# A change to a kernel

A Trainium2 kernel in raw Bass. Each change is traced through the code before it is run; then its result is given, and at the end why.

## The inputs

The reference program's inputs, by name, type and shape:

~~~text
L0_attn_a_x: float32 [8, 256, 128]
L0_attn_a_in_proj_w: float32 [4, 512, 128]
L0_attn_a_conv_w: float32 [4, 256, 4]
L0_attn_a_conv_b: float32 [4, 256]
L0_attn_a_x_proj_w: float32 [4, 40, 256]
L0_attn_a_dt_proj_w: float32 [4, 256, 8]
L0_attn_a_dt_proj_b: float32 [4, 256]
L0_attn_a_A_log: float32 [4, 256, 16]
L0_attn_a_D: float32 [4, 256]
L0_attn_a_out_proj_w: float32 [4, 128, 256]
L0_attn_b_w_qkv: float32 [384, 128]
L0_attn_b_b_qkv: float32 [384]
L0_attn_b_w_proj: float32 [128, 128]
L0_attn_b_b_proj: float32 [128]
L0_attn_b_pos_independent: float32 [32, 2]
L0_ffn_w_gate: float32 [352, 128]
L0_ffn_w_up: float32 [352, 128]
L0_ffn_w_down: float32 [128, 352]
~~~

## The kernel

This version passes the check below. Parts that the changes do not touch are left out, as marked.

~~~python
from contextlib import ExitStack
import numpy as np
import concourse.bass as bass
from concourse import mybir
P = 128
F32 = mybir.dt.float32
BF16 = mybir.dt.bfloat16
U32 = mybir.dt.uint32
ALU = mybir.AluOpType
ACT = mybir.ActivationFunctionType
AX = mybir.AxisListType.X
BATCH, SEQ, DIM = 8, 256, 128
# ... lines 13 to 15 left out
INNER = 2 * DIM
HALVES = INNER // P
BANK = 512
# ... lines 19 to 25 left out
CHUNKS = TILES // CH_TILES
# ... lines 27 to 30 left out
HEADS, HD = 16, 8
# ... lines 32 to 52 left out
class Core:
    def __init__(self, nc, ctx):
# ... lines 55 to 57 left out
        self.ident = self.sb("ident", [P, P])
# ... lines 59 to 64 left out
        self.wgT = self.sb("wgT", [P, FTILES * P])
# ... lines 66 to 68 left out
        self.acc = ctx.enter_context(nc.psum_tensor("acc", [P, 4 * BANK], F32))
    def sb(self, name, shape, dt=F32, ctx=None):
        return (ctx or self.ctx).enter_context(self.nc.sbuf_tensor(name, shape, dt))
    def sem(self, name):
        return self.ctx.enter_context(self.nc.semaphore(name))
# ... lines 74 to 77 left out
        self.core = core
# ... lines 79 to 103 left out
NPAIR = DEPTH * PAIRS
SUBS = 16
SG = 4
NSUB = NPAIR * SUBS
# ... lines 108 to 116 left out
        self.banks, self.s_u, self.s_delta = banks, s_u, s_delta
# ... lines 118 to 148 left out
    def bank(self, kind, n):
        at = self.nth[kind, n] % 2
        return self.banks[:, at * BANK:(at + 1) * BANK]
# ... lines 152 to 157 left out
    def wait_read(self, eng, kind, n):
        if kind[:2] == "dt":
            eng.wait_ge(self.s_delta, 2 * n + int(kind[2:]) + 1)
        elif kind[:4] == "conv":
            eng.wait_ge(self.s_u, 2 * n + int(kind[4:]) + 1)
        else:
            eng.wait_ge(*self.reader[kind, n])
def mamba_stage(core, x, w_xi, w_z, w_xp, w_dt, w_out, chan, ident_in, c_rows, diag_rows, w_ffn, norm):
    nc, ident = core.nc, core.ident
    inj = core.acc[:, :].rearrange("p (b n) -> p b n", b=2)
    y = core.ring[:, 0:2 * BANK]
    core.minus_step = core.sb("minus_step", [P, 1])
    with ExitStack() as stage:
# ... lines 171 to 175 left out
        wxi = sb("wxi", [P, 2, INNER])
        diag_cw = sb("diag_cw", [P, 2, HALVES, CONV, HALF])
        wz = sb("wz", [P, 2, INNER])
        wx = sb("wx", [P, 2, HALVES, XP_COLS])
        wd = sb("wd", [P, 2, INNER])
# ... lines 181 to 190 left out
        du_t = sb("du_t", [P, 2, 2, 2 * INNER])
# ... lines 192 to 202 left out
        def place(name, shape):
# ... lines 204 to 207 left out
        core.stage = "ffn_weights"
        ffn_weights = Weights(core, place, core.stage, w_ffn)
# ... lines 210 to 225 left out
        s_inj, s_dec, s_scan = sem("injected"), sem("decayed"), sem("scanned")
# ... lines 227 to 232 left out
        def tiles(p):
# ... lines 234 to 242 left out
        with nc.Block(no_gpsimd_drain=True) as block:
            @block.sync
            def _(sp):
                def weights(la):
                    b = la % 2
                    sp.dma_start(wxi[:, b, :], w_xi[la]).then_inc(s_wxi, 16)
# ... lines 249 to 268 left out
                def b_store(n):
# ... lines 270 to 278 left out
                    (row, _), (block, _), (one, _) = z.ap
# ... lines 280 to 292 left out
                sp.dma_start(core.resid[:, tiles(0), :], x_t[:, tiles(0), :]).then_inc(s_x[0], 16)
                sp.dma_start(ident[:, :], ident_in).then_inc(s_const, 16)
                weights(0)
                sp.dma_start(core.resid[:, tiles(1), :], x_t[:, tiles(1), :]).then_inc(s_x[1], 16)
                for p in range(2, PAIRS):
                    sp.dma_start(core.resid[:, tiles(p), :], x_t[:, tiles(p), :]).then_inc(s_x[p], 16)
# ... lines 299 to 308 left out
                for n in range(NPAIR):
# ... lines 310 to 320 left out
                    if n % PAIRS == 0 and lay(n) + 1 < DEPTH:
                        if n:
                            ring.wait_filled(sp, "out", n - 1)
                        weights(lay(n) + 1)
            @block.tensor
            def _(t):
                def first_turn(p):
                    t.wait_ge(s_norm, p + 1)
                    for i in range(4):
                        last = nc.tensor.transpose(core.acc[:, p * BANK + i * P:p * BANK + (i + 1) * P], core.normed[:, 4 * p + i, :], ident[:, :])
                    last.then_inc(s_turn, 1)
                def second_xi():
                    t.wait_ge(s_cur1, PAIRS - 1)
                    for h in range(HALVES):
                        nc.tensor.matmul(core.acc[:, (2 + h) * BANK:(3 + h) * BANK], wxi[:, 0, h * P:(h + 1) * P], cur[:, seqs(1), :],
                                         start=True, stop=True).then_inc(s_xi1, 1)
                def xi(n, h):
# ... lines 338 to 344 left out
                    nc.tensor.matmul(ring.bank(kind, n), wxi[:, b, h * P:(h + 1) * P], cur[:, seqs(n % PAIRS), :],
# ... lines 346 to 380 left out
                def bt(n):
                    for e in range(2):
# ... lines 383 to 385 left out
                        for q in range(2):
                            last = nc.tensor.transpose(ring.bank(f"bt{e}", n)[:, q * STATE:(q + 1) * STATE], bc[at, n % 2, q * P:(q + 1) * P],
                                                       ident[at, at])
# ... lines 389 to 400 left out
                def dut(n, e):
# ... lines 402 to 404 left out
                    for q in range(2):
                        for h in range(HALVES):
                            at = q * INNER + h * P
                            last = nc.tensor.transpose(ring.bank(kind, n)[:, at:at + P], du[:, h, e, q * P:(q + 1) * P], ident[:, :])
# ... lines 409 to 426 left out
                def inject(K):
                    if K >= NSUB:
                        return
                    n, (g, h, e) = K // SUBS, sub(K % SUBS)
                    need(t, s_scan, K - 1)
# ... lines 432 to 441 left out
                    for q in range(2):
                        for j in range(2):
                            rows = slice(j * HALF, (j + 1) * HALF)
                            at = j * BANK + q * HALF * SG
                            for m in range(2):
                                chans = q * INNER + h * P + m * HALF
# ... lines 448 to 463 left out
                def add_states(H, parts=range(2)):
                    e = H % 2
                    for part in parts:
                        if part == 0:
                            t.wait_ge(s_prod, 2 * H + 2)
                        for s in (2 * part, 2 * part + 1):
                            for i in range(2):
                                rows = slice(i * HALF, (i + 1) * HALF)
                                at = slice(i * BANK + e * SEQ, i * BANK + (e + 1) * SEQ)
                                for h in range(HALVES):
                                    last = nc.tensor.matmul(y[h * HALF:(h + 1) * HALF, at], ident[rows, rows], prod[rows, H % PRODS, h, s, :],
# ... lines 475 to 490 left out
                inject(0)
                inject(1)
                dut(0, 1)
                for n in range(NPAIR):
                    more, H = n + 1 < NPAIR, n * HSUMS
                    for k in range(SUBS):
                        inject(n * SUBS + k + 2)
                        if n == 0 and k == 0:
                            conv(1, range(CONV))
                        if k == 0 and n:
                            add_states(H - 2)
                        if k == 1 and n:
                            add_states(H - 1, [0])
                        if k == 2 and more:
                            xp(n + 1)
                        if k == 3 and more:
                            bt(n + 1)
                        if k == 3 and n:
                            add_states(H - 1, [1])
                        if k == 4:
                            if more:
                                dt(n + 1)
                            skip(n)
                            add_states(H, [0])
                        if k == 5:
                            add_states(H, [1])
                            add_states(H + 1, [0])
                        if k == 6:
                            add_states(H + 1, [1])
                            add_states(H + 2, [0])
                        if k == 7:
                            add_states(H + 2, [1])
                        if k == 8 and n:
                            out(n - 1)
                        if k == 8:
                            add_states(H + 3, [0])
                        if k == 8 and n == 0:
                            z(0, 0)
                            z(0, 1)
                        if k == 9 and more:
                            z(n + 1, 0)
                            z(n + 1, 1)
                        if not more and k in (9, 10, 11):
                            turn_weights(k - 9)
                        if k == 10:
                            add_states(H + 3, [1])
                        if k == 11:
                            if more:
                                dut(n + 1, 0)
                                dut(n + 1, 1)
                            add_states(H + 4, [0])
                        if k == 12:
                            if n + 2 < NPAIR:
                                xi(n + 2, 0)
                                xi(n + 2, 1)
                            add_states(H + 4, [1])
                        if k == 13:
                            add_states(H + 5)
                        if k in (14, 15) and n + 2 < NPAIR:
                            conv(n + 2, range(2 * (k - 14), 2 * (k - 13)))
                        if k == 15 and not more:
                            add_states(H + 6)
                add_states(NPAIR * HSUMS - 1)
                out(NPAIR - 1)
            @block.scalar
            def _(a):
                def first_norm(p):
                    a.wait_ge(s_mom, p + 1)
                    nc.scalar.activation(core.lnvar[:, tiles(p)], core.meanvar[:, tiles(p), 1], ACT.Ln, bias=core.eps[:, :]).then_inc(s_log0, 1)
                    a.wait_ge(s_log0, p + 1)
                    nc.scalar.activation(core.rstd[:, tiles(p)], core.lnvar[:, tiles(p)], ACT.Exp, scale=-0.5).then_inc(s_rstd, 1)
                def first_copy():
                    a.wait_ge(s_turn, 1)
                    src = core.acc[:, 0:BANK].rearrange("p (b t) -> p b t", b=2)
                    nc.scalar.activation(cur[:, seqs(0), :], src, ACT.Copy).then_inc(s_cur0, 1)
                def a_rates(la):
                    b = la % 2
                    a.wait_ge(s_chan, 16 * (la + 1))
                    nc.scalar.activation(a_exp[:, :, :], ch[:, b, :, ALOG:], ACT.Exp).then_inc(s_aexp, 1)
                    a.wait_ge(s_aexp, la + 1)
                    nc.scalar.activation(a_neg[:, b], a_exp[:, :, :], ACT.Copy, scale=-1.0).then_inc(s_aneg, 1)
                def read_xi(n):
                    for h in range(HALVES):
                        kind = f"xi{h}"
                        if h == 0 and n == 2:
                            a.wait_ge(s_conv1, 2)
                        if h == 0 and n > 2:
                            ring.wait_filled(a, "conv1", n - 1)
                        ring.wait_filled(a, kind, n)
                        src = ring.bank(kind, n).rearrange("p (b t) -> p b t", b=2)
                        nc.scalar.activation(xpad[:, h, :, CONV - 1:], src, ACT.Copy).then_inc(ring.s_act, 1)
                def silu_u(n):
                    for h in range(HALVES):
                        if h == 0:
                            need(a, s_skip, n - 1)
                            need(a, s_du, 2 * (n - 1))
                        if n == 1:
                            a.wait_ge(s_conv1, h + 1)
                        else:
                            ring.wait_filled(a, f"conv{h}", n)
                        src = y[:, h * BANK:(h + 1) * BANK] if n == 1 else ring.bank(f"conv{h}", n)
                        nc.scalar.activation(u[:, n % 2, h, :], src, ACT.Silu, bias=ch[:, lay(n) % 2, h, CB:CB + 1]).then_inc(s_u, 1)
                def silu_gate(n):
                    ring.wait_read(a, "z1", n)
                    nc.scalar.activation(gate[:, n % 2], gate[:, n % 2], ACT.Silu).then_inc(s_gate, 1)
                def read_weights(m):
                    kind = ("gate", "up", "down")[m]
                    ring.wait_filled(a, kind, NPAIR - 1)
                    ffn_weights.scalar(a, m, ring.bank(kind, NPAIR - 1)).then_inc(ring.s_act, 1)
                def read_xp(n):
                    if n >= 2:
                        a.wait_ge(s_scr, 64 * (n - 1))
                    ring.wait_filled(a, "xp", n)
                    src = ring.bank("xp", n)[:, 0:SEQ].rearrange("p (j q r) -> p j q r", j=2, q=2)
                    nc.scalar.activation(in_time(bc[:, n % 2, :]), src, ACT.Identity, bias=ident_pair[:, RANK:RANK + 1]).then_inc(ring.s_act, 1)
                def read_bt(n):
                    if n >= 2:
                        a.wait_ge(s_diag_rows, 32 * (n - 1))
                    for e in range(2):
                        ring.wait_filled(a, f"bt{e}", n)
                        dst = b_t[:, n % 2].rearrange("p (g a) s -> p g a s", g=SG)[:, :, 2 * e:2 * e + 2, :].rearrange("p g q s -> p q g s")
                        src = ring.bank(f"bt{e}", n)[:, 0:2 * STATE].rearrange("p (q g s) -> p q g s", q=2, s=SG)
                        nc.scalar.activation(dst, src, ACT.Copy).then_inc(ring.s_act, 1)
                def magnitude(n, e):
                    ring.wait_filled(a, f"dt{e}", n)
                    need(a, s_delta, 2 * n - 1 + e)
# ... lines 617 to 644 left out
                def decays(K):
                    if K >= NSUB:
# ... lines 647 to 652 left out
                    need(a, s_scan, K - DECAYS + 1)
# ... lines 654 to 724 left out
            def _(v):
# ... lines 726 to 746 left out
                def first_copy(p):
                    v.wait_ge(s_turn, p + 1)
                    src = core.acc[:, p * BANK:(p + 1) * BANK].rearrange("p (b t) -> p b t", b=2)
# ... lines 750 to 770 left out
                def second_pad():
                    ring.wait_filled(v, "conv1", 0)
                    for h in range(HALVES):
                        v.wait_ge(s_xi1, h + 1)
                        src = core.acc[:, (2 + h) * BANK:(3 + h) * BANK].rearrange("p (b t) -> p b t", b=2)
                        nc.vector.tensor_copy(xpad[:, h, :, CONV - 1:], src).then_inc(s_xpad1, 1)
                def scans(K):
# ... lines 778 to 784 left out
                    last.then_inc(s_scan, 1)
# ... lines 786 to 792 left out
                def add_out(n):
                    ring.wait_filled(v, "out", n)
                    at = core.resid[:, tiles(n % PAIRS), :].rearrange("p t d -> p (t d)")
# ... lines 796 to 799 left out
                nc.vector.tensor_tensor(ident_pair[:, :], ident[:, 0:HALF], ident[:, HALF:P], ALU.add).then_inc(s_mask, 1)
# ... lines 801 to 837 left out
            def _(p):
# ... lines 839 to 865 left out
                def products(K):
                    n, (g, h, e) = K // SUBS, sub(K % SUBS)
                    p.wait_ge(s_scan, K + 1)
# ... lines 869 to 891 left out
class Norm:
    def __init__(self, core, tag):
        self.core = core
        self.offset = core.sb(f"{tag}_offset", [P, TILES])
        self.s_stats, self.s_mom, self.s_log, self.s_rstd, self.s_off, self.s_norm = (
            core.sem(f"{tag}_{n}") for n in ("stats", "moments", "logvar", "rstd", "offset", "normed"))
    def tiles(self, c):
        return slice(c * CH_TILES, (c + 1) * CH_TILES)
    def vector_moments(self, v, c):
        nc, core = self.core.nc, self.core
# ... lines 902 to 908 left out
    def scalar_rstd(self, a, c):
        nc, core, at = self.core.nc, self.core, self.tiles(c)
# ... lines 911 to 915 left out
        nc, core = self.core.nc, self.core
# ... lines 917 to 922 left out
    def vector_offset(self, v, c):
        core, at = self.core, self.tiles(c)
# ... lines 925 to 929 left out
        nc, core = self.core.nc, self.core
# ... lines 931 to 936 left out
class Rounder:
    def __init__(self, core, sb, tag, blocks, depth=2):
        self.core, self.blocks, self.depth = core, blocks, depth
# ... lines 940 to 944 left out
        self.s_scales = core.steps(f"{core.stage}_{tag}_scales", "max scale inverse below")
        self.s_normal = core.sem(f"{core.stage}_{tag}_normalised")
        self.s_exponent = core.sem(f"{core.stage}_{tag}_exponent")
        self.s_step = core.sem(f"{core.stage}_{tag}_step")
        self.s_round = core.steps(f"{core.stage}_{tag}_rounds", "shifted rounded")
        self.s_dequant = core.sem(f"{core.stage}_{tag}_dequantised")
# ... lines 951 to 982 left out
    def vector_round(self, v, c):
        nc, i = self.core.nc, c % self.depth
        value, step = self.value[:, i, :], self.step[:, i, :]
        v.wait_ge(self.s_step, c + 1)
        nc.vector.scalar_tensor_tensor(value, step, HALF_STEP, value, ALU.add, ALU.add).then_inc(self.s_round.sem, 1)
        self.s_round.wait(v, "shifted", c)
        nc.vector.scalar_tensor_tensor(value, value, HALF_STEP, step, ALU.subtract, ALU.subtract).then_inc(self.s_round.sem, 1)
    def pool_dequant(self, p, dst, c):
        i = c % self.depth
        self.s_round.wait(p, "rounded", c)
        self.core.nc.gpsimd.tensor_tensor(dst, self.blocked(self.value[:, i, :]), self.spread(self.scale[:, i, :]),
                                          ALU.mult).then_inc(self.s_dequant, 1)
class Inputs:
    def __init__(self, core, sb, norm):
        self.core, self.norm = core, norm
        self.q = Rounder(core, sb, "x", CH // BLK)
        self.xq = sb("xq", [P, CHUNKS, CH])
        self.normed = core.normed[:, :, :].rearrange("p t (b k) -> p (t b) k", k=BLK)
    def blocks(self, c):
        return self.normed[:, c * (CH // BLK):(c + 1) * (CH // BLK), :]
    def vector_scales(self, v, c):
        v.wait_ge(self.norm.s_norm, c + 1)
        self.q.vector_scales(v, self.blocks(c), c)
    def pool_normal(self, p, c):
        p.wait_ge(self.norm.s_norm, c + 1)
        self.q.pool_normal(p, self.blocks(c), c)
    def pool_dequant(self, p, c):
        self.q.pool_dequant(p, self.q.blocked(self.xq[:, c, :]), c)
class Weights:
    def __init__(self, core, sb, tag, w_ffn):
        self.core, self.w_ffn = core, w_ffn
        self.raw = sb("raw", [P, WCOLS])
        self.deq = sb("deq", [P, WCOLS])
        self.s_raw = core.sem(f"{tag}_weights_loaded")
        self.quant = Rounder(core, sb, "w", WCOLS // BLK, 1)
        self.blocks = self.quant.blocked(self.raw[:, :])
    def load(self, sp):
        sp.dma_start(self.raw[:, :], self.w_ffn).then_inc(self.s_raw, 16)
    def vector_scales(self, v):
        v.wait_ge(self.s_raw, 16)
        self.quant.vector_scales(v, self.blocks, 0)
    def pool_normal(self, p):
        p.wait_ge(self.s_raw, 16)
        self.quant.pool_normal(p, self.blocks, 0)
    def pool_dequant(self, p):
        self.quant.pool_dequant(p, self.quant.blocked(self.deq[:, :]), 0)
    def tensor(self, t, m, bank):
        nc, ident, deq = self.core.nc, self.core.ident, self.deq
        if m == 0:
            t.wait_ge(self.quant.s_dequant, 1)
        for j in range(FTILES):
            at = (m * FTILES + j) * P
            rows, cols = (P, P) if m < 2 else (FK[j], FK[j])
            last = nc.tensor.transpose(bank[0:rows, j * P:(j + 1) * P], deq[:, at:at + cols], ident[:, :])
        return last
    def scalar(self, a, m, bank):
        nc, core = self.core.nc, self.core
        if m < 2:
            return nc.scalar.activation((core.wgT, core.wuT)[m][:, :], bank[:, 0:FTILES * P], ACT.Copy)
# ... lines 1042 to 1047 stand in the diff
    with ExitStack() as stage:
        def sb(name, shape, dt=F32):
            return core.sb(f"{tag}_{name}", shape, dt, stage)
        early = CHUNKS - 1 if inputs else 0
        x = inputs or Inputs(core, sb, norm)
        xqT = sb("xqT", [P, 2, CH])
        silu = sb("silu", [P, 2, FFN])
        h = sb("h", [P, 2, HCOLS])
        hq = sb("hq", [P, 2, HCOLS])
        hqT = sb("hqT", [P, 2, FTILES, 2 * P])
        s_xT, s_gu, s_hT, s_down = (core.sem(f"{tag}_{n}") for n in ("x_transposed", "gate_up", "h_transposed", "down"))
        s_xTc, s_silu, s_hTc = (core.sem(f"{tag}_{n}") for n in ("x_copied", "silu_ready", "h_copied"))
        s_h, s_add, s_out = (core.sem(f"{tag}_{n}") for n in ("h_ready", "added", "stored"))
        qh = Rounder(core, sb, "h", HCOLS // BLK, 4)
        def bank(t, n):
            return t[:, n * BANK:(n + 1) * BANK]
        gate_bank = [bank(ring, 1), bank(ring, 2)]
        up_bank = [bank(ring, 3), bank(acc, 0)]
# ... lines 1066 to 1071 stand in the diff
                if attention:
                    attention.load(sp)
                if out is not None:
                    to = out.rearrange("b (c p) d -> p (b c) d", p=P)
                    ends = [2, 4, 6, 7, 8]
                    for i, (first, end) in enumerate(zip([0] + ends, ends)):
                        sp.wait_ge(s_add, end)
                        at = slice(2 * first, 2 * end)
                        sp.dma_start(to[:, at, :], core.resid[:, at, :]).then_inc(s_out, 16)
                    sp.wait_ge(s_out, 16 * len(ends))
            @block.vector
            def _(v):
                def hidden(k):
                    need(v, qh.s_normal, k - 1)
                    for i in range(2):
                        n = 2 * k + i
                        v.wait_ge(s_silu, n + 1)
                        nc.vector.tensor_tensor(h[:, k % 2, i * FFN:(i + 1) * FFN], silu[:, i, :], up_bank[i][:, 0:FFN],
                                                ALU.mult).then_inc(s_h, 1)
                    v.wait_ge(s_h, 2 * (k + 1))
                    qh.vector_scales(v, qh.blocked(h[:, k % 2, :]), k)
                def add(k):
                    v.wait_ge(s_down, k + 1)
                    at = resid_flat[:, k * 2 * P:(k + 1) * 2 * P]
                    nc.vector.tensor_tensor(at, at, down_bank[k % 2], ALU.add).then_inc(s_add, 1)
                if early:
                    norm.vector_moments(v, 3)
                    norm.vector_offset(v, 3)
                    x.vector_scales(v, 3)
                else:
                    x.vector_scales(v, 0)
                    norm.vector_moments(v, 3)
                    x.q.vector_exponent(v, 0)
                    norm.vector_offset(v, 3)
                    x.vector_scales(v, 1)
                    x.q.vector_round(v, 0)
                    x.q.vector_exponent(v, 1)
                    x.vector_scales(v, 2)
                    x.q.vector_round(v, 1)
                for k in range(HSTEPS + 3):
                    if k < HSTEPS:
                        hidden(k)
                    if k == 1 and not early:
                        x.vector_scales(v, 3)
                    if 1 <= k <= HSTEPS:
                        qh.vector_exponent(v, k - 1)
                    if k in (0, 2) and k // 2 + 2 >= early:
                        x.q.vector_exponent(v, k // 2 + 2)
                    if 2 <= k <= HSTEPS + 1:
                        qh.vector_round(v, k - 2)
                    if k in (1, 3) and k // 2 + 2 >= early:
                        x.q.vector_round(v, k // 2 + 2)
                    if attention and k == HSTEPS + 2:
                        attention.norm.vector_normalise(v, 0)
                    if k >= 5:
                        add(k - 5)
                    if attention and k == HSTEPS + 1:
                        v.wait_ge(s_add, 2)
                        attention.norm.vector_moments(v, 0)
# ... lines 1131 to 1140 left out
            @block.gpsimd
            def _(p):
                def h_normal(k):
                    qh.pool_normal(p, qh.blocked(h[:, k % 2, :]), k)
                def h_dequant(k):
                    need(p, s_hT, k - 1)
                    qh.pool_dequant(p, qh.blocked(hq[:, k % 2, :]), k)
                if early:
                    x.pool_normal(p, 3)
                else:
                    x.pool_normal(p, 0)
                    x.pool_dequant(p, 0)
                    x.pool_normal(p, 1)
                    x.pool_dequant(p, 1)
                    x.pool_normal(p, 2)
                for k in range(1, HSTEPS + 3):
                    if 3 <= k < HSTEPS:
                        qh.s_round.wait(p, "rounded", k - 3)
                    if k <= HSTEPS:
                        h_normal(k - 1)
                    if k >= 3:
                        h_dequant(k - 3)
                    if k in (2, 4) and k // 2 + 1 >= early:
                        x.pool_dequant(p, k // 2 + 1)
                    if k == 2 and not early:
                        x.pool_normal(p, 3)
            @block.tensor
            def _(t):
                def turn_x(c):
                    t.wait_ge(x.q.s_dequant, c + 1)
                    need(t, s_xTc, c)
                    for i in range(CH_TILES):
                        last = nc.tensor.transpose(ring[:, i * P:(i + 1) * P], x.xq[:, c, i * P:(i + 1) * P], ident[:, :])
                    last.then_inc(s_xT, 1)
                def gate_up(k):
                    c = k // 2
                    t.wait_ge(s_xTc, c + 1)
                    for i in range(2):
                        n = 2 * k + i
                        need(t, s_silu, n - 1)
                        at = xqT[:, c % 2, (n % CH_TILES) * P:(n % CH_TILES + 1) * P]
                        nc.tensor.matmul(gate_bank[i][:, 0:FFN], at, core.wgT[:, 0:FFN], start=True, stop=True)
                        need(t, s_h, n - 1)
                        nc.tensor.matmul(up_bank[i][:, 0:FFN], at, core.wuT[:, 0:FFN], start=True, stop=True).then_inc(s_gu, 1)
                def turn_h(k):
                    t.wait_ge(qh.s_dequant, k + 1)
                    need(t, s_hTc, k)
                    for i in range(2):
                        for j in range(FTILES):
                            at = i * FFN + j * P
                            last = nc.tensor.transpose(hT_bank[j][0:FK[j], i * P:(i + 1) * P], hq[:, k % 2, at:at + FK[j]], ident[:, :])
                    last.then_inc(s_hT, 1)
                def down(k):
                    t.wait_ge(s_hTc, k + 1)
                    need(t, s_add, k - 1)
                    if k == 1:
                        t.wait_ge(s_xTc, CHUNKS)
                    for i in range(2):
                        for j in range(FTILES):
# ... lines 1200 to 1209 stand in the diff
                        turn_x(k // 2 + 1)
                    if k >= 3:
# ... lines 1212 to 1217 stand in the diff
                down(HSTEPS - 1)
                if attention:
                    attention.wait(t)
                    t.wait_ge(s_silu, 2 * HSTEPS)
                    t.wait_ge(s_xTc, CHUNKS)
                    attention.tensor_strips(t, 0)
                    t.wait_ge(s_add, HSTEPS)
                    attention.tensor_strips(t, 1)
            @block.scalar
            def _(a):
                def copy_x(c):
                    a.wait_ge(s_xT, c + 1)
                    need(a, s_gu, (c - 1) * CH_TILES)
                    nc.scalar.activation(xqT[:, c % 2, :], ring[:, 0:CH], ACT.Copy).then_inc(s_xTc, 1)
                def gate(k):
                    for i in range(2):
                        n = 2 * k + i
                        a.wait_ge(s_gu, n + 1)
                        need(a, s_h, n - 1)
                        nc.scalar.activation(silu[:, i, :], gate_bank[i][:, 0:FFN], ACT.Silu).then_inc(s_silu, 1)
                def copy_h(k):
                    a.wait_ge(s_hT, k + 1)
                    need(a, s_down, k - 1)
                    nc.scalar.activation(hqT[:, k % 2, 0:2, :], bank(acc, 1).rearrange("p (j n) -> p j n", j=2), ACT.Copy)
                    nc.scalar.activation(hqT[0:FK[2], k % 2, 2, :], hT_bank[2][0:FK[2], :], ACT.Copy).then_inc(s_hTc, 1)
                if early:
                    copy_x(0)
                    norm.scalar_rstd(a, 3)
                    norm.scalar_normalise(a, 3)
                    nc.scalar.preload_act_table_set(SILU)
                else:
                    norm.scalar_rstd(a, 3)
                    x.q.scalar_step(a, 0)
                    norm.scalar_normalise(a, 3)
                    nc.scalar.preload_act_table_set(SILU)
                    copy_x(0)
                    x.q.scalar_step(a, 1)
                gate(0)
                copy_x(1)
                for k in range(HSTEPS + 3):
                    if 1 <= k <= HSTEPS:
                        qh.scalar_step(a, k - 1)
                    if k in (0, 2) and k // 2 + 2 >= early:
                        x.q.scalar_step(a, k // 2 + 2)
                    if k + 1 < HSTEPS:
                        gate(k + 1)
                    if k in (2, 4):
                        copy_x(k // 2 + 1)
                    if attention and k == HSTEPS + 2:
                        attention.norm.scalar_rstd(a, 0)
                    if k >= 3:
                        copy_h(k - 3)
                    if attention and k == HSTEPS:
                        nc.scalar.preload_act_table_set(EXP_LOG)
                if attention:
                    attention.scalar_copy(a)
                    attention.norm.scalar_rstd(a, 1)
UNITS = BATCH * HEADS // 2
GROUPS = UNITS // 2
CH_BATCH = CH // SEQ
MAX_ROW = 2 * HD
S_LEAD, PV_LAG, TURN_LAG, OUT_LAG = 3, 3, 4, 12
EARLY = 2
FIRST_DENSE = {-3: "x", -1: "q", 1: "k", 2: "v"}
ITERATIONS = range(-S_LEAD, UNITS + 6)
class Banks:
    def __init__(self, core):
        ring, acc = core.ring, core.acc
        self.space = {"s0": ring[:, 0:2 * BANK], "s1": ring[:, 2 * BANK:4 * BANK], "t0": acc[:, 0:BANK], "t1": acc[:, BANK:2 * BANK],
                      "v": acc[:, 2 * BANK:3 * BANK], "a": acc[:, 3 * BANK:4 * BANK]}
# ... lines 1288 to 1302 left out
    def bank(self, kind, n):
        return self.space[self.at[kind, n][0]]
# ... lines 1305 to 1314 left out
    def wait_read(self, eng, kind, n):
        name, nth = self.at[kind, n]
        eng.wait_ge(self.s_read[name], nth + 1)
def iteration(u):
# ... lines 1319 to 1322 left out
    piece("s", u + S_LEAD, UNITS)
    piece("t0", u, UNITS)
    piece("t1", u, UNITS)
# ... lines 1326 to 1342 left out
class AttentionTiles:
    LOADS = 7 + 4 * STRIPS
    def __init__(self, core, w_qkv, w_p, b_qk, b_v, b_p, pos_q, pos_k, w_strip, b_strip, mask_in):
        self.wqkv = core.sb("att_wqkv", [P, 3, DIM])
# ... lines 1347 to 1355 left out
        self.core, self.banks, self.norm = core, Banks(core), Norm(core, "att")
        self.s_load = core.sem("att_loaded")
        self.plain = [(self.wqkv[:, :, :], w_qkv), (self.wstrip[:, :, :, :], w_strip), (self.wp[:, :], w_p), (self.bqk[:, :], b_qk),
# ... lines 1359 to 1374 left out
    def tensor_turn(self, t):
        t.wait_ge(self.norm.s_norm, 1)
        for i in range(CH_TILES):
            last = self.core.nc.tensor.transpose(self.banks.bank("x", 0)[:, i * P:(i + 1) * P], self.core.normed[:, i, :], self.core.ident[:, :])
# ... lines 1379 to 1383 left out
        nc, banks = self.core.nc, self.banks
# ... lines 1385 to 1394 left out
        nc, banks, qk = self.core.nc, self.banks, self.qk
# ... lines 1396 to 1401 left out
def attention_stage(core, tiles, x):
    nc, ident = core.nc, core.ident
    qk, xT, banks, norm = tiles.qk, tiles.xT, tiles.banks, tiles.norm
    with ExitStack() as stage:
# ... lines 1406 to 1432 left out
        def score_bank(u):
            return banks.bank("s", u).rearrange("p (h n) -> p h n", h=2)
        def diagonal(ap):
            return ap.rearrange("p h (c n) -> p h c n", n=P)[:, :, 0::2, :]
        with nc.Block(no_gpsimd_drain=True) as block:
            @block.sync
            def _(sp):
# ... lines 1440 to 1446 left out
            def _(t):
                def turn_x(c):
                    banks.wait_free(t, "x", c)
                    t.wait_ge(norm.s_norm, c + 1)
                    for i in range(CH_TILES):
                        last = nc.tensor.transpose(banks.bank("x", c)[:, i * P:(i + 1) * P], core.normed[:, c * CH_TILES + i, :], ident[:, :])
                    banks.fill(last, "x", c)
                def project(a, c):
# ... lines 1455 to 1457 left out
                    banks.fill(nc.tensor.matmul(banks.bank(kind, c), tiles.wqkv[:, a, :], xT[:, :], start=True, stop=True), kind, c)
                def project_v(c):
                    banks.wait_free(t, "v", c)
                    banks.wait_read(t, "x", c)
                    for i in range(CH_TILES):
                        last = nc.tensor.matmul(banks.bank("v", c)[:, i * P:(i + 1) * P], xT[:, i * P:(i + 1) * P], tiles.wqkv[:, 2, :],
                                                start=True, stop=True)
                    banks.fill(last, "v", c)
                def mask_scores(u):
                    banks.wait_free(t, "s", u)
                    for i in range(2):
                        nc.tensor.matmul(diagonal(score_bank(u)[:, i:i + 1, 0:SPAN])[:, 0], ident_b[:, :], mask_b[:, :, :],
                                         start=True, stop=False, skip_group_check=True)
                def score(u, i, tile):
                    b, g, js = where(u)
                    q, k = (qk[strip(js[i]), a, b // CH_BATCH, g, b % CH_BATCH, :] for a in range(2))
                    out = score_bank(u)[:, i, :]
# ... lines 1475 to 1486 left out
                def both_scores(s, u):
                    scored, turned = 0 <= s < UNITS, 0 <= u < UNITS
# ... lines 1489 to 1504 left out
                def turn_peaks(g):
# ... lines 1506 to 1508 left out
                    for c in range(2):
                        last = nc.tensor.transpose(banks.bank("peak", g)[:, c * P:(c + 1) * P], npk[:, g % 2, c, :], ident[:, :])
                    banks.fill(last, "peak", g)
                def mix(g):
                    banks.wait_free(t, "mix", g)
                    t.wait_ge(s_causal, 2 * g + 2)
                    t.wait_ge(s_ones, 1)
                    b, hg = g // HGROUPS, g % HGROUPS
                    banks.wait_read(t, "v", b // CH_BATCH)
                    om = banks.bank("mix", g)
                    for c in range(2):
                        for j in range(STRIPS):
                            rows = slice(j * STRIP, j * STRIP + HD + 1)
                            v = vals[:, 2 * b + c, hg * STRIPS + j, :]
                            pT = probs[:, g % 3, j, :]
                            if c == 0:
                                nc.tensor.matmul(om[rows, 0:SEQ], v, pT[:, 0:SEQ], start=True, stop=False, skip_group_check=True)
                            else:
                                last = nc.tensor.matmul(om[rows, P:SEQ], v, pT[:, SEQ:SPAN], start=False, stop=True, skip_group_check=True)
                    banks.fill(last, "mix", g)
                def turn_mixed(g):
                    banks.wait_free(t, "turn", g)
                    banks.wait_read(t, "mix", g)
                    for c in range(2):
                        last = nc.tensor.transpose(banks.bank("turn", g)[:, c * P:(c + 1) * P], mixed[:, g % 2, c * P:(c + 1) * P], ident[:, :])
                    banks.fill(last, "turn", g)
                def turn_context(b):
                    banks.wait_free(t, "ctx", b)
                    banks.wait_read(t, "turn", HGROUPS * (b + 1) - 1)
                    for c in range(2):
                        last = nc.tensor.transpose(banks.bank("ctx", b)[:, c * P:(c + 1) * P], ctx[:, b % 2, c, :], ident[:, :])
                    banks.fill(last, "ctx", b)
                def project_out(b):
                    banks.wait_free(t, "proj", b)
                    banks.wait_read(t, "ctx", b)
                    for c in range(2):
                        last = nc.tensor.matmul(banks.bank("proj", b)[:, c * P:(c + 1) * P], ctxT[:, c * P:(c + 1) * P], tiles.wp[:, :],
                                                start=True, stop=True)
                    banks.fill(last, "proj", b)
                for g in range(2, HGROUPS):
                    tiles.tensor_strips(t, g)
                project_v(0)
                t.wait_ge(s_maskb, 2)
                for u in ITERATIONS:
                    work = iteration(u)
                    both_scores(u + S_LEAD, u)
                    for kind, n in work:
                        if kind == "peak":
                            turn_peaks(n)
                        if kind == "mix":
                            mix(n)
                        if kind == "turn":
                            turn_mixed(n)
                        if kind == "ctx":
                            turn_context(n)
                        if kind == "proj":
                            project_out(n)
                        if kind == "x":
                            turn_x(n)
                        if kind == "q":
                            project(0, n)
                        if kind == "k":
# ... lines 1571 to 1576 stand in the diff
                    banks.wait_filled(v, "v", c)
                    dst = vals[:, chunk(c), :, 0:HD]
                    src = banks.bank("v", c).rearrange("p (t h d) -> p t h d", t=CH_TILES, d=HD)
                    bias = tiles.bv[:, :].rearrange("p (h d) -> p h d", d=HD).unsqueeze(1).broadcast_to([P, CH_TILES, HEADS, HD])
                    banks.read(nc.vector.tensor_tensor(dst, src, bias, ALU.add), "v", c)
                def peaks(u):
                    b, hg, js = where(u)
                    g, at = u // 2, slice(js[0] * STRIP + MAX_ROW, js[1] * STRIP + MAX_ROW + 1, STRIP)
                    banks.wait_filled(v, "s", u)
                    if g >= 2:
                        banks.wait_filled(v, "peak", g - 2)
                    nc.vector.tensor_reduce(npk[:, g % 2, 0, at], score_bank(u)[:, :, 0:P], AX, ALU.max, negate=True)
                    last = nc.vector.tensor_reduce(npk[:, g % 2, 1, at], score_bank(u)[:, :, P:SPAN], AX, ALU.max, negate=True)
                    banks.read(last, "s", u)
                def add_row(g):
                    b, hg = g // HGROUPS, g % HGROUPS
                    banks.wait_filled(v, "peak", g)
                    q = qk[:, 0, b // CH_BATCH, hg, b % CH_BATCH, :]
                    banks.read(nc.vector.tensor_tensor(q, q, banks.bank("peak", g)[:, 0:SEQ], ALU.add), "peak", g)
                def normalise_heads(g):
                    b, hg = g // HGROUPS, g % HGROUPS
                    banks.wait_filled(v, "turn", g)
                    if b >= 2:
                        banks.wait_filled(v, "ctx", b - 2)
                    src = banks.bank("turn", g)[:, 0:SEQ].rearrange("p (c j r) -> p c j r", c=2, j=STRIPS)
                    nc.vector.reciprocal(inv[:, g % 2], src[:, :, :, HD]).then_inc(s_inv, 1)
                    v.wait_ge(s_inv, g + 1)
                    dst = ctx[:, b % 2, :, hg * STRIP:(hg + 1) * STRIP].rearrange("p c (j d) -> p c j d", d=HD)
                    scale = inv[:, g % 2].unsqueeze(3).broadcast_to([P, 2, STRIPS, HD])
                    banks.read(nc.vector.tensor_tensor(dst, src[:, :, :, 0:HD], scale, ALU.mult), "turn", g)
                def add_out(b):
                    banks.wait_filled(v, "proj", b)
                    v.wait_ge(s_bias, b // CH_BATCH + 1)
                    at = core.resid[:, 2 * b:2 * b + 2, :].rearrange("p c d -> p (c d)")
                    banks.read(nc.vector.tensor_tensor(at, at, banks.bank("proj", b)[:, 0:SEQ], ALU.add), "proj", b)
                for g in range(2, HGROUPS):
                    tiles.vector_strips(v, g)
                values(0)
                v.wait_ge(s_npk, 1)
                for u in ITERATIONS:
                    work = iteration(u)
                    for kind, n in work:
                        if kind == "peak":
                            add_row(n)
                    if 0 <= u and u % per == 2 and u // per + EARLY < CHUNKS:
                        norm.vector_normalise(v, u // per + EARLY)
                    for kind, n in work:
                        if kind == "s":
                            peaks(n)
                    for kind, n in work:
                        if kind == "turn":
                            normalise_heads(n)
                        if kind == "proj":
                            add_out(n)
                        if kind == "v":
                            values(n)
                    if 0 <= u and u % per == 0 and u // per + EARLY < CHUNKS:
                        norm.vector_moments(v, u // per + EARLY)
                    if ready(u, 1) is not None:
# ... lines 1636 to 1646 left out
            def _(p):
# ... lines 1648 to 1654 left out
                def out_bias(c):
                    p.wait_ge(norm.s_norm, c + 1)
                    at = core.resid[:, chunk(c), :]
                    nc.gpsimd.tensor_tensor(at, at, tiles.bp[:, :].unsqueeze(1).broadcast_to([P, CH_TILES, DIM]), ALU.add).then_inc(s_bias, 1)
                nc.gpsimd.memset(npk[:, :, :, :], 0.0).then_inc(s_npk, 1)
                nc.gpsimd.memset(vals[:, :, :, HD:HD + 1], 1.0).then_inc(s_ones, 1)
                tiles.wait(p)
                nc.gpsimd.tensor_copy(ident_b[:, :], ident[:, :]).then_inc(s_maskb, 1)
                nc.gpsimd.tensor_copy(mask_b[:, :, :], tiles.mask[:, :].unsqueeze(1).broadcast_to([P, 2, P])).then_inc(s_maskb, 1)
                for c in range(EARLY):
                    out_bias(c)
                for u in range(UNITS):
# ... lines 1667 to 1674 left out
            def _(a):
# ... lines 1676 to 1680 left out
                def add_bias(m, c):
# ... lines 1682 to 1684 left out
                    banks.read(nc.scalar.activation(dense[:, m, :], banks.bank(kind, c), ACT.Identity, bias=tiles.bqk[:, m:m + 1]), kind, c)
# ... lines 1686 to 1703 left out
                for u in ITERATIONS:
                    if 0 <= u < UNITS:
# ... lines 1706 to 1726 left out
def build(nc, x, w_xi, w_z, w_xp, w_dt, w_out, chan, ident_in, w_ffn, w_qkv, w_p, b_qk, b_v, b_p, pos_q, pos_k, w_strip, b_strip, mask_in, out):
    with ExitStack() as ctx:
        core = Core(nc, ctx)
# ... lines 1730 to 1733 left out
        tiles = AttentionTiles(core, w_qkv, w_p, b_qk, b_v, b_p, pos_q, pos_k, w_strip, b_strip, mask_in)
        ffn_stage(core, "ffn1", norm, attention=tiles)
        core.stage = "ffn2"
        inputs = Inputs(core, lambda name, shape: core.sb(f"ffn2_{name}", shape), Norm(core, "ffn2"))
        attention_stage(core, tiles, inputs)
        ffn_stage(core, "ffn2", inputs.norm, inputs, out=out)
def mamba_arrays(in_w, conv_w, conv_b, xp_w, dt_w, dt_b, a_log, d_skip, out_w):
    f = np.float32
    w_in = in_w.transpose(0, 2, 1)
    w_xi = np.ascontiguousarray(w_in[:, :, 0:INNER])
    w_z = np.ascontiguousarray(w_in[:, :, INNER:])
    def turned(m):
        return m.reshape(DEPTH, HALVES, 2, HALF, -1).transpose(0, 2, 1, 3, 4).reshape(DEPTH, INNER, -1)
# ... lines 1747 to 1820 left out
~~~

## The check

Each version is built for the chip and then run in the instruction-level simulator with its race detector on. The run must end, and the outputs must be finite and agree with the reference within bounds. A version can fail by a data race, a semaphore race, a deadlock, NaN or inf, wrong values, a read of memory that it has not written, or a refusal by the build. The simulator fills memory that was never written with NaN and refuses most reads of bytes that still belong to an earlier tile.

## Change 1, to the kernel above

~~~diff
--- before.py
+++ after.py
@@ -1042,6 +1042,9 @@
         for j in range(FTILES):
             last = nc.scalar.activation(core.wdT[0:FK[j], j, :], bank[0:FK[j], j * P:(j + 1) * P], ACT.Copy)
         return last
+def keep_busy(nc, place, weights, columns, times):
+    for _ in range(times):
+        nc.tensor.matmul(place, weights, columns, start=True, stop=True)
 def ffn_stage(core, tag, norm, inputs=None, attention=None, out=None):
     nc, ring, acc, ident = core.nc, core.ring, core.acc, core.ident
     core.stage = tag
@@ -1066,6 +1069,8 @@
         hT_bank = [bank(acc, 1)[:, 0:2 * P], bank(acc, 1)[:, 2 * P:4 * P], bank(acc, 2)[:, 0:2 * P]]
         down_bank = [bank(acc, 3)[:, 0:2 * P], bank(ring, 0)[:, 0:2 * P]]
         resid_flat = core.resid[:, :, :].rearrange("p t d -> p (t d)")
+        unused = bank(acc, 2)[:, 2 * P:4 * P]
+        busy_first, busy_between, busy_behind = (0, {2: 3, 3: 4}, {6: 4, 7: 2, 8: 2, 9: 1}) if early else (10, {2: 5, 3: 1, 4: 2}, {6: 4, 7: 4})
         with nc.Block(no_gpsimd_drain=True) as block:
             @block.sync
             def _(sp):
@@ -1200,10 +1205,14 @@
                             last = nc.tensor.matmul(down_bank[k % 2][:, i * P:(i + 1) * P], hqT[0:FK[j], k % 2, j, i * P:(i + 1) * P],
                                                     core.wdT[0:FK[j], j, :], start=(j == 0), stop=(j == FTILES - 1))
                     last.then_inc(s_down, 1)
+                def busy(times):
+                    keep_busy(nc, unused, ident[:, :], core.wgT[:, 0:2 * P], times)
+                busy(busy_first)
                 turn_x(0)
                 gate_up(0)
                 turn_x(1)
                 for k in range(HSTEPS + 3):
+                    busy(busy_between.get(k, 0))
                     if k + 1 < HSTEPS:
                         gate_up(k + 1)
                     if k in (2, 4):
@@ -1212,6 +1221,7 @@
                         turn_h(k - 3)
                     if k >= 4:
                         down(k - 4)
+                    busy(busy_behind.get(k, 0))
                 if attention:
                     t.wait_ge(s_h, 2 * HSTEPS)
                     attention.tensor_turn(t)
@@ -1571,6 +1581,9 @@
                             project(1, n)
                         if kind == "v":
                             project_v(n)
+                    if u + S_LEAD >= UNITS:
+                        banks.wait_read(t, "s", UNITS - 1)
+                        keep_busy(nc, score_bank(UNITS - 1)[:, 0, 0:2 * P], ident[:, :], tiles.wqkv[:, 0:2, :], 2 if u < UNITS else 1)
             @block.vector
             def _(v):
                 def values(c):
~~~

### Trace

1. The hunks in order.
- Hunk 1 adds `keep_busy`: `times` matmuls into `place` with `start=True, stop=True`, with no semaphore and no wait.
- Hunk 2 adds `unused = bank(acc, 2)[:, 2 * P:4 * P]`, PSUM `acc` columns 1280..1535, and the counts for each stage.
- Hunk 3 adds `busy`, which reads `ident` and `core.wgT[:, 0:256]` and writes `unused`. It is called before `turn_x(0)` and at the top of each trip k.
- Hunk 4 calls `busy` at the end of each trip k.
- Hunk 5 adds, in attention, `wait_read(t, "s", UNITS - 1)` and busy matmuls into `score_bank(63)[:, 0, 0:256]`, reading `ident` and `wqkv[:, 0:2, :]`.

2. Are the operands legal? All inputs are fp32 SBUF tiles and the output is fp32 PSUM, [128, 256], inside one bank of 512 columns. `wgT` has `FTILES * P` columns. `hT_bank` has three entries and `FK[2]` is used, so FTILES = 3 and 384 ≥ 256. `wqkv[:, 0:2, :]` is 2 × 128 = 256 contiguous columns against a flat output of 256. The sizes agree, and whether the builder wants equal dimension counts is not printed. No SBUF or PSUM is allocated.

3. Who wrote the inputs? `ident` is loaded in the Mamba block. `wgT` is written there by `ffn_weights.scalar` through `read_weights`. `gate_up(0)` reads `core.wgT` with no wait on a weights semaphore, so the order comes from the end of the earlier block, and `busy(busy_first)` sits behind the same boundary. `wqkv` is loaded by `attention.load(sp)`, and TensorE passes `attention.wait(t)` in ffn1, before the attention block. All inputs are finite data, so the busy results are finite too.

4. Who else uses bank `acc` 2 in `ffn_stage`? `hT_bank[2] = bank(acc, 2)[:, 0:2 * P]`. `turn_h` writes it on TensorE. `copy_h` reads it on ScalarE: `hT_bank[2][0:FK[2], :]`, followed by `.then_inc(s_hTc, 1)`. The busy matmuls write columns 256..511 of that bank on all 128 partitions, so they cover quadrant 0, which `copy_h` reads for any `FK[2]` ≥ 1. The Trainium skill, page "PSUM — Partial Sum Buffer", states that two engines on one bank and quadrant at once collide even at disjoint columns, and that guards go by bank, not by address. The question is whether each busy call is ordered against every `copy_h`.

5. Constants. TILES = 8 · 256 / 128 = 16 and `add(k)` covers two tiles, so HSTEPS = 8, which matches `ends = [2, 4, 6, 7, 8]`. The loop runs k = 0..10. `early` is 0 in ffn1, where `inputs` is None. In ffn2 it is `CHUNKS - 1` = 3, since `vector_moments(v, 3)` names the last chunk.

6. ffn1, `busy(10)` and k = 2, 3. These calls come before `turn_h(0)`, which is issued later in trip 3. The same page states that matmuls start and complete in program order. `copy_h(0)` waits `s_hT ≥ 1`, raised by the last transpose of `turn_h(0)`, so these writes finish before the first read. The written-bits do no harm either: nothing accumulates in bank `acc` 2, because `down` accumulates in `bank(acc, 3)` and `bank(ring, 0)`.

7. ffn1, k = 4, `busy_between[4] = 2`. The TensorE order is:
- trip 3: `busy(1)`, `gate_up(4)`, `turn_h(0)` raising `s_hT` to 1, `busy(0)`;
- trip 4: `busy(2)` directly.

No wait lies between `turn_h(0)` and `busy(2)`. The first wait on `s_hTc` comes later in trip 4, in `turn_h(1)` as `need(t, s_hTc, 1)`. On ScalarE, `copy_h(0)` in trip 3 waits `s_hT ≥ 1` and `need(a, s_down, -1)`, then reads bank 1 and bank 2.

Could an earlier TensorE wait imply that `copy_h(0)` is done? It cannot, because `copy_h(0)` depends on `turn_h(0)`, the instruction group just before. Could `copy_h(0)` be ordered after `busy(2)`? Its only TensorE waits are `s_hT ≥ 1` and the empty `s_down` wait. The ScalarE instructions ahead of it in trip 3 are `scalar_step(a, 2)` and `gate(4)`, and `gate(4)` waits `s_gu ≥ 10`, raised by `gate_up(4)` before `turn_h(0)`. Neither direction is ordered: a TensorE write and a ScalarE read share bank `acc` 2, quadrant 0.

8. Would the overlap be real in time? ScalarE runs `gate(4)` and the bank 1 copy before it reaches bank 2, so two short matmuls may finish first. No semaphore edge makes that so. The check counts a PSUM bank conflict among its races, and whether the detector works by bank or by byte is not printed.

9. ffn1, `busy_behind` at k = 6 and 7. Trip 6 runs `gate_up(7)`, then `turn_h(3)` raising `s_hT` to 4, then `down(2)` with `t.wait_ge(s_hTc, 3)`, then `busy(4)`. The wait covers `copy_h(2)` only. `copy_h(3)` waits `s_hT ≥ 4` and `need(a, s_down, 2)`, the latter raised by `down(1)` in trip 5. It is therefore free while `down(2)` and `busy(4)` run. These four matmuls come later than those of step 7, close to the time `copy_h(3)` reaches bank 2. Trip 7 repeats this: `down(3)` waits `s_hTc ≥ 4`, and `busy(4)` stands against `copy_h(4)`, which raises `s_hTc` to 5.

10. ffn2. `busy_first` is 0. The calls at k = 2 and 3 precede `turn_h(0)` and close as in step 6. The calls behind k = 6, 7, 8 and 9 (4, 2, 2 and 1 matmuls) each follow `down(k - 4)`, which waits `s_hTc ≥ k - 3`. `copy_h(k - 3)` raises it to k − 2 and stays unordered, which gives four more open pairs.

11. Attention. UNITS = 64 and u runs from −3 to 69, so the new branch fires for u = 61..69. Can `banks.wait_read(t, "s", 63)` hang? At u = 60, `both_scores(63, 60)` fills "s" 63, and `piece("s", u + S_LEAD, UNITS)` puts `peaks(63)` in VectorE's trip 60. `peaks(63)` waits on that fill and on "peak" g − 2 = 29. `peaks(62)` has the same g = 31 and sits in trip 59, which suggests that this fill comes before trip 61, but the lines that place "peak" are left out. After the wait, `banks.read(last, "s", u)` has fired on the second `tensor_reduce`, VectorE's last read of that bank. The bank map and ScalarE's readers are left out, so no fault is shown here.

12. Values. Nothing printed reads what the busy matmuls leave in `unused` or in the overwritten score columns. `copy_h` reads columns 0..255 of bank 2 only. In `attention.tensor_strips` at the end of ffn1, later TensorE writes follow the busy matmuls in program order.

13. Weighing. The build should accept the new matmuls, the inputs are written and no deadlock shows. The first fault met is the unordered pair of step 7: `busy(2)` at k = 4 of ffn1 against `copy_h(0)` on bank `acc` 2. The pairs of steps 9 and 10 follow, and the missing edge holds on every schedule. The version would pass only if the detector compares bytes alone, since the columns are disjoint, or if it flags a bank only on overlap in time and none occurs. The forecast is a data race in the form of a PSUM bank conflict between the busy matmuls and `copy_h`.

Verdict before the run: it fails with a data race (chance of passing: 33 in 100).

### Result

The version failed with a data race.

~~~text
PsumBankConflict: PSUM bank conflict (core 0): Activation READ(acc) and the earlier PE WRITE(acc) both use PSUM bank 6, partitions 0-31, and nothing orders them: the earlier instruction is PE instruction #4937 and engine Activation is only synchronized with PE instructions through #4935.
Prior Instruction I-11954 :  PE Matmult out=[dt.float32@acc_set+1280:[[2048, 128], [1, 256]]] in=[dt.float32@wgT_set:[[384, 128], [1, 256]], dt.float32@ident_set:[[128, 128], [1, 128]]] start_tensor_calc=True stop_tensor_calc=True tile_size=(128, 128) tile_position=(0, 0) 
Current Instruction I-12195 : ACT Activation out=[dt.float32@ffn1_hqT_set+512:[[1536, 96], [1, 256]]] in=[dt.float32@acc_set+1024:[[2048, 96], [1, 256]], 0, 1, 0] func=ActivationFunctionType.Copy  update:S[ffn1_h_copied]++1
~~~

## Trying a fix

Step 7 found it: ACT's `hqT`+512 copy reads `acc`+1024 in slot 0, fitting `copy_h(0)`. It is ordered through PE #4935, likely the last transpose of `turn_h(0)`; #4937 is then the second matmul of `busy(2)`. That call needs `s_hTc` ≥ 1. The calls of steps 9 and 10 need k - 2.

~~~diff
--- before.py
+++ after.py
@@ -1206,6 +1206,8 @@
                                                     core.wdT[0:FK[j], j, :], start=(j == 0), stop=(j == FTILES - 1))
                     last.then_inc(s_down, 1)
-                def busy(times):
-                    keep_busy(nc, unused, ident[:, :], core.wgT[:, 0:2 * P], times)
+                def busy(times, copied=0):
+                    if times:
+                        need(t, s_hTc, copied)
+                        keep_busy(nc, unused, ident[:, :], core.wgT[:, 0:2 * P], times)
                 busy(busy_first)
                 turn_x(0)
@@ -1213,5 +1215,5 @@
                 turn_x(1)
                 for k in range(HSTEPS + 3):
-                    busy(busy_between.get(k, 0))
+                    busy(busy_between.get(k, 0), k - 3)
                     if k + 1 < HSTEPS:
                         gate_up(k + 1)
@@ -1222,5 +1224,5 @@
                     if k >= 4:
                         down(k - 4)
-                    busy(busy_behind.get(k, 0))
+                    busy(busy_behind.get(k, 0), k - 2)
                 if attention:
                     t.wait_ge(s_h, 2 * HSTEPS)
~~~

Each busy group now follows every `copy_h` whose transposes were issued before it, and later copies follow it through `s_hT`. No cycle shows: `copy_h(k - 3)` needs `gate_up(k + 1)` where k + 1 < HSTEPS, `turn_h(k - 3)` and `down(k - 5)`, all issued before the wait behind trip k. The next `turn_h` waits for the same count. What remains is the attention stage, whose bank map is left out and may put another kind in the score bank. Chance of passing: 80 in 100.

The patched version passed the check.

The pass confirms that the bank check accepts the busy calls once `need(t, s_hTc, ...)` stands before them, and that no deadlock appears; the patched version was not run on a chip. The patch cures the fault and keeps every busy matmul. It gives up the overlap of those matmuls with `copy_h`. No run tested the waits of `busy_behind` alone, and the forecast's doubt about the attention hunk's bank map rested on left-out lines.

## Why change 1 failed

Accesses by two engines to one PSUM bank and quadrant must be ordered, even at disjoint columns. The rule comes from the message and from the Trainium skill, page "PSUM — Partial Sum Buffer".

In the passing kernel the only printed writer in bank `acc` 2 during the loop was `turn_h`, held by `need(t, s_hTc, k)`, with `copy_h` held by `a.wait_ge(s_hT, k + 1)`.

A chip would be harmed whenever the two accesses overlap in time: the page reports `PSUM_COLLISION` and mostly wrong data for the reader.

The trace in hindsight. Step 7 decided it, on the bank rule of step 4. The message settles the doubt of steps 8 and 13: the detector works by bank and partition range, and it reports a missing order, not an overlap in time. It confirms the 384 columns of `wgT` from step 2 and gives `FK[2]` = 96. The pairs of steps 9 and 10 were not reported, and the patched version orders them too. Step 7 took the unprinted `need` as empty at −1. Step 11 rested on left-out lines; the patched version keeps that attention code, and its pass shows no fault there in the simulator only.

To carry over. When filler matmuls or other new accesses are aimed at a spare part of PSUM, list every other engine that touches the same bank and quadrant, whatever the columns. Check that each new access is ordered before or after each of theirs, by a semaphore wait directly or through a chain of waits and program order.
